# A change to a kernel

A Trainium2 kernel in Tile for eight cores. Each change is traced through the code before it is run; then its result is given, and at the end why.

## The inputs

From the reference program:

~~~python
kernel_name = 'mk_cond_seq_d2_seqx_r4_95e627'
~~~

The reference program's inputs, by name, type and shape, before any split over the cores:

~~~text
x: bfloat16 [4, 512, 288]
cond_1152: bfloat16 [4, 288]
L0_cond_w_adaln: bfloat16 [288, 1728]
L0_cond_b_adaln: bfloat16 [1728]
L0_cond_w_qkv: bfloat16 [288, 864]
L0_cond_b_qkv: bfloat16 [864]
L0_cond_w_proj: bfloat16 [288, 288]
L0_cond_b_proj: bfloat16 [288]
L0_cond_w_gate: bfloat16 [288, 4]
L0_cond_w1: bfloat16 [4, 288, 1152]
L0_cond_b1: bfloat16 [4, 1152]
L0_cond_w2: bfloat16 [4, 1152, 288]
L0_cond_b2: bfloat16 [4, 288]
L1_cond_P: bfloat16 [288, 64]
L1_cond_W: bfloat16 [2016, 288]
L1_cond_b: bfloat16 [2016]
~~~

## The kernel

This version passes the check below.

~~~python
import concourse.bass as bass
import concourse.tile as tile
from concourse import mybir
F32 = mybir.dt.float32
BF = mybir.dt.bfloat16
U32 = mybir.dt.uint32
I32 = mybir.dt.int32
ALU = mybir.AluOpType
ACTF = mybir.ActivationFunctionType
AX = mybir.AxisListType
C = 288
NH = 16
HD = 18
NE = 4
HID = 1152
NCHOL = (6, 4)
NSIGN = (14, 6)
WARM1 = 12
CUT = 6
NSQ = 5
def input_shard_spec():
    return {
        "x": (("core_a", "core_b"), None, None),
        "cond_1152": (("core_a", "core_b"), None),
    }
def kernel(tc, ins, outs):
    nc = tc.nc
    pid = nc.partition_id()
    half = pid % 2
    x = ins["x"]
    cond = ins["cond_1152"]
    w_ad, b_ad = ins["L0_cond_w_adaln"], ins["L0_cond_b_adaln"]
    w_qkv, b_qkv = ins["L0_cond_w_qkv"], ins["L0_cond_b_qkv"]
    w_proj, b_proj = ins["L0_cond_w_proj"], ins["L0_cond_b_proj"]
    w_gate = ins["L0_cond_w_gate"]
    w1, b1, w2, b2 = ins["L0_cond_w1"], ins["L0_cond_b1"], ins["L0_cond_w2"], ins["L0_cond_b2"]
    P, W, bW = ins["L1_cond_P"], ins["L1_cond_W"], ins["L1_cond_b"]
    out = outs[0]
    V, A, G, T, SY = nc.vector, nc.scalar, nc.gpsimd, nc.tensor, nc.sync
    from contextlib import ExitStack
    with ExitStack() as st:
        cp = st.enter_context(tc.sbuf_pool(name="const", bufs=1))
        wk = st.enter_context(tc.sbuf_pool(name="work", bufs=2))
        ptp = st.enter_context(tc.sbuf_pool(name="pt", bufs=6))
        hp = st.enter_context(tc.sbuf_pool(name="hmid", bufs=2))
        psS = st.enter_context(tc.psum_pool(name="psS", bufs=2))
        psA = st.enter_context(tc.psum_pool(name="psA", bufs=1))
        psO = st.enter_context(tc.psum_pool(name="psO", bufs=1))
        psQ = st.enter_context(tc.psum_pool(name="psQ", bufs=1))
        psE = st.enter_context(tc.psum_pool(name="psE", bufs=1))
        dp = st.enter_context(tc.tile_pool(name="dram", bufs=1, space=bass.MemoryType.DRAM))
        def S_tile(shape, dt, name):
            return psS.tile(shape, dt, name=name, tag="S")
        def A_tile(shape, dt, name):
            return psA.tile(shape, dt, name=name, tag="A")
        _cache = {}
        def one(shape, dt=F32, name=None):
            if name not in _cache:
                _cache[name] = cp.tile(shape, dt, name=name)
            return _cache[name]
        def O_tile(shape, dt, name):
            return psO.tile(shape, dt, name=name, tag="O")
        def E_tile(shape, dt, name):
            return psE.tile(shape, dt, name=name, tag="E")
        x_sb = one([128, 4, C], BF, "x_sb")
        xin = x[0, :, :]
        wad = one([97, 3, 6 * C], BF, "wad")
        wad_src = w_ad.rearrange("(c p) n -> p c n", p=96)
        c_col = one([96, 3], BF, "c_col")
        c_bc = one([128, C], BF, "c_bc")
        wq_sb = one([128, 2, 3 * C], BF, "wq_sb")
        wq3 = one([128, 2, 72], BF, "wq3")
        wv3 = one([32, C], BF, "wv3")
        brow = one([1, 3 * C], BF, "brow")
        p_sb = one([96, 3, 64], BF, "p_sb")
        wq_src = w_qkv[0:256, :].rearrange("(c p) n -> p c n", p=128)
        A.dma_start(out=x_sb[:, 0:2, :], in_=xin[bass.ds(half * 256, 256), :].rearrange("(t p) c -> p t c", p=128))
        A.dma_start(out=x_sb[:, 2:4, :], in_=xin[bass.ds((1 - half) * 256, 256), :].rearrange("(t p) c -> p t c", p=128))
        SY.dma_start(out=c_col[:], in_=cond.rearrange("o (c p) -> p (o c)", p=96), allow_slow_non_contiguous=True)
        SY.dma_start(out=p_sb[:], in_=P.rearrange("(c p) d -> p c d", p=96))
        SY.dma_start(out=wad[0:96, :, 0:576], in_=wad_src[:, :, 0:576])
        SY.dma_start(out=wad[96:97, 2, :], in_=b_ad[None, :])
        SY.dma_start(out=brow[:], in_=b_qkv[None, :])
        SY.dma_start(out=wq_sb[:, :, 0:576], in_=wq_src[:, :, 0:576])
        for j in range(4):
            SY.dma_start(out=wq3[32 * j:32 * j + 32, :, :],
                         in_=w_qkv[256:288, 0:576].rearrange("p (k n) -> p k n", k=2)[:, :, 72 * j:72 * j + 72])
        SY.dma_start(out=wq_sb[:, :, 576:864], in_=wq_src[:, :, 576:864])
        SY.dma_start(out=wv3[:], in_=w_qkv[256:288, 576:864])
        bv_bc = one([128, C], BF, "bv_bc")
        SY.dma_start(out=bv_bc[:], in_=b_qkv[None, 576:864].to_broadcast([128, C]))
        SY.dma_start(out=c_bc[:], in_=cond[0:1, :].to_broadcast([128, C]))
        w_sb = one([126, 16, C], BF, "w_sb")
        SY.dma_start(out=w_sb[:], in_=W.rearrange("(p c) k -> p c k", p=126))
        bW_sb = one([126, 16], BF, "bW_sb")
        SY.dma_start(out=bW_sb[:], in_=bW.rearrange("(p c) -> p c", p=126))
        SY.dma_start(out=wad[0:96, :, 576:], in_=wad_src[:, :, 576:])
        wp_sb = one([96, 3, C], BF, "wp_sb")
        SY.dma_start(out=wp_sb[:], in_=w_proj.rearrange("(g p) c -> p g c", p=96))
        bp_row = one([1, C], BF, "bp_row")
        SY.dma_start(out=bp_row[:], in_=b_proj[None, :])
        wg_sb = one([128, 3, NE], BF, "wg_sb")
        SY.dma_start(out=wg_sb[:, 0:2, :], in_=w_gate[0:256, :].rearrange("(c p) e -> p c e", p=128))
        SY.dma_start(out=wg_sb[0:32, 2, :], in_=w_gate[256:288, :])
        w1_sb = one([128, NE, 2, HID], BF, "w1_sb")
        w1c = one([128, NE, 3, 128], BF, "w1c")
        w2_sb = one([128, NE, 9, C], BF, "w2_sb")
        b1_row = one([36, 128], BF, "b1_row")
        SY.dma_start(out=b1_row[:], in_=b1.rearrange("e (t p) -> (e t) p", p=128))
        b2_sb = one([NE, C], BF, "b2_sb")
        SY.dma_start(out=b2_sb[:], in_=b2[:, :])
        w1c_src = w1[:, 256:288, :].rearrange("e p (t c) -> p e t c", c=128)
        for rg, ts in ((0, (0, 2)), (1, (1, 3)), (2, (4, 6)), (3, (5, 7))):
            for sl, t in enumerate(ts):
                SY.dma_start(out=w1c[32 * rg:32 * rg + 32, :, sl, :], in_=w1c_src[:, :, t, :])
        SY.dma_start(out=w1c[0:32, :, 2, :], in_=w1c_src[:, :, 8, :])
        def load_experts(es):
            for e in es:
                SY.dma_start(out=w1_sb[:, e], in_=w1[e, 0:256, :].rearrange("(c p) h -> p c h", p=128))
                SY.dma_start(out=w2_sb[:, e], in_=w2[e].rearrange("(t p) c -> p t c", p=128))
        load_experts((0, 1))
        idb = one([128, 128], BF, "idb")
        G.memset(idb[:], 0.0)
        G.affine_select(out=idb[:], in_=idb[:], compare_op=ALU.not_equal, fill=1.0, base=0, pattern=[[-1, 128]], channel_multiplier=1)
        ones = one([128, 128], BF, "ones")
        V.memset(ones[:], 1.0)
        onef = one([128, 1], F32, "onef")
        V.memset(onef[:], 1.0)
        mhalf = one([128, 4], F32, "mhalf")
        V.memset(mhalf[:], -0.5)
        econ = one([128, 2], F32, "econ")
        V.memset(econ[:], 2.718281828459045)
        ok = one([128, 4], F32, "ok")
        V.memset(ok[:], 1.0)
        wqk = one([128, 2, 2, NH, 32], BF, "wqk")
        wqk3 = one([128, 2, 4, 32], BF, "wqk3")
        V.memset(wqk[:], 0.0)
        V.memset(wqk3[:], 0.0)
        va = one([128, 4, NH, HD + 1], BF, "va")
        V.memset(va[:], 1.0)
        bpad = one([1, 2, NH, 32], BF, "bpad")
        G.memset(bpad[:], 0.0)
        G.memset(bpad[:, 1, :, HD:HD + 1], 1.0)
        scol = one([97, 3], BF, "scol")
        V.memset(scol[:], 1.0)
        td = one([1, 1], F32, "td")
        A.activation(td[:], onef[0:1, :], ACTF.Tanh)
        th = one([96, 3], F32, "th")
        A.activation(th[:], c_col[:], ACTF.Tanh, scale=0.5)
        t2 = one([96, 3], F32, "t2")
        def chain_setup():
            idf = one([64, 64], F32, "idf")
            G.memset(idf[:], 0.0)
            G.affine_select(out=idf[:], in_=idf[:], compare_op=ALU.not_equal, fill=1.0, base=0, pattern=[[-1, 64]], channel_multiplier=1)
            nmask = one([64, 2, 64], F32, "nmask")
            G.memset(nmask[:], 0.0)
            for i in range(2):
                G.affine_select(out=nmask[:, i, :], in_=nmask[:, i, :], compare_op=ALU.is_ge, fill=-1.0, base=0, pattern=[[-1, 64]], channel_multiplier=1)
            g_ps = psQ.tile([64, 64], F32, name="g_ps", tag="Q")
            for c in range(3):
                T.matmul(g_ps[:], lhsT=p_sb[:, c, :], rhs=p_sb[:, c, :], start=(c == 0), stop=(c == 2))
            GI = one([64, 128], F32, "GI")
            V.tensor_copy(out=GI[:, 0:64], in_=g_ps[:])
            V.tensor_copy(out=GI[:, 64:128], in_=idf[:])
            pt_ps = psQ.tile([64, C], BF, name="pt_ps", tag="Q")
            for c in range(3):
                T.transpose(pt_ps[:, c * 96:(c + 1) * 96], p_sb[:, c, :], idb[0:96, 0:96])
            GB = one([64, 128], BF, "GB")
            V.tensor_copy(out=GB[:, 0:64], in_=g_ps[:])
            V.tensor_copy(out=GB[:, 64:128], in_=idf[:])
            pT = one([64, C], F32, "pT")
            V.tensor_copy(out=pT[:], in_=pt_ps[:])
        chain_setup()
        KS = (96, 96, 97)
        def mod_cols(ps, col, v):
            for cc in range(2):
                for k in range(3):
                    T.matmul(ps[:, col + cc:col + cc + 1], lhsT=wad[0:KS[k], k, v * C + cc * 128: v * C + cc * 128 + 128],
                             rhs=scol[0:KS[k], k:k + 1], start=(k == 0), stop=(k == 2))
            for k in range(3):
                for j in range(4):
                    T.matmul(ps[32 * j:32 * j + 32, col + 2:col + 3], lhsT=wad[0:KS[k], k, v * C + 256: v * C + 288],
                             rhs=scol[0:KS[k], k:k + 1], start=(k == 0), stop=(k == 2), tile_position=(0, 32 * j))
        def stats(src, mv, ve, rstd, t0, n):
            for t in range(t0, t0 + n):
                bs = wk.tile([128, 6], F32, name="bs", tag="bs")
                V.bn_stats(out=bs[:], in_=src[:, t, :])
                V.bn_aggr(out=mv[:, t, :], in_=bs[:])
            V.tensor_scalar(out=ve[:, t0:t0 + n], in0=mv[:, t0:t0 + n, 1], scalar1=1e-6, scalar2=None, op0=ALU.add)
            G.tensor_tensor(out=rstd[:, t0:t0 + n], in0=ve[:, t0:t0 + n], in1=mhalf[:, 0:n], op=ALU.pow)
        def normalize(src, xh, mv, rstd, t):
            V.tensor_scalar(out=xh[:, t, 0:256], in0=src[:, t, 0:256], scalar1=mv[:, t, 0:1], scalar2=rstd[:, t:t + 1], op0=ALU.subtract, op1=ALU.mult)
            V.tensor_scalar(out=xh[:, t, 256:384].rearrange("p (r c) -> p r c", r=4),
                            in0=src[:, t, 256:288].unsqueeze(1).to_broadcast([128, 4, 32]),
                            scalar1=mv[:, t, 0:1], scalar2=rstd[:, t:t + 1], op0=ALU.subtract, op1=ALU.mult)
        def modulate(dst, c, ps, m, act):
            if act:
                A.activation(dst[:, c, :], ps, ACTF.Identity, scale=m[:, 3 + c:4 + c], bias=m[:, c:c + 1])
            else:
                V.tensor_scalar(out=dst[:, c, :], in0=ps, scalar1=m[:, 3 + c:4 + c], scalar2=m[:, c:c + 1], op0=ALU.mult, op1=ALU.add)
        xh1 = one([128, 4, 384], BF, "xh1")
        mv1 = one([128, 4, 2], F32, "mv1")
        ve1 = one([128, 4], F32, "ve1")
        rstd1 = one([128, 4], F32, "rstd1")
        m1 = one([128, 6], F32, "m1")
        bcol = one([128, 8], F32, "bcol")
        xmT = one([128, 3, 512], BF, "xmT")
        with tc.manual_schedule(engines={mybir.EngineType.DVE}):
            stats(x_sb, mv1, ve1, rstd1, 0, 2)
            stats(x_sb, mv1, ve1, rstd1, 2, 2)
            V.scalar_tensor_tensor(out=t2[:], in0=th[:], scalar=1.0, in1=c_col[:], op0=ALU.add, op1=ALU.mult)
            V.tensor_scalar(out=scol[0:96, :], in0=t2[:], scalar1=0.5, scalar2=None, op0=ALU.mult)
            normalize(x_sb, xh1, mv1, rstd1, 0)
            normalize(x_sb, xh1, mv1, rstd1, 1)
            m1_ps = A_tile([128, 6], F32, "m1_ps")
            mod_cols(m1_ps, 0, 0)
            mod_cols(m1_ps, 3, 1)
            V.tensor_copy(out=bpad[:, :, :, 0:HD], in_=brow[:, 0:576].rearrange("p (k h d) -> p k h d", k=2, d=HD))
            normalize(x_sb, xh1, mv1, rstd1, 2)
            V.tensor_copy(out=m1[:, 0:3], in_=m1_ps[:, 0:3])
            V.tensor_scalar(out=m1[:, 3:6], in0=m1_ps[:, 3:6], scalar1=1.0, scalar2=None, op0=ALU.add)
            normalize(x_sb, xh1, mv1, rstd1, 3)
            tp = S_tile([128, 4, 512], BF, "tp1")
            for t in range(4):
                for c in range(3):
                    T.transpose(tp[:, c, t * 128:(t + 1) * 128], xh1[:, t, c * 128:(c + 1) * 128], idb[:])
            bc_ps = A_tile([128, 8], F32, "bc_ps")
            for k in range(2):
                for g in range(4):
                    T.matmul(bc_ps[:, k * 4 + g:k * 4 + g + 1], lhsT=bpad[0:1, k, 4 * g:4 * g + 4, :].rearrange("p h d -> p (h d)"),
                             rhs=ones[0:1, 0:1], start=True, stop=True)
            V.tensor_copy(out=bcol[:], in_=bc_ps[:])
            V.tensor_copy(out=wqk3[:, :, :, 0:HD], in_=wq3[:].rearrange("p k (h d) -> p k h d", d=HD))
            for c in range(3):
                modulate(xmT, c, tp[:, c, :], m1, c == 1)
        for c in range(2):
            G.tensor_copy(out=wqk[:, c, :, :, 0:HD], in_=wq_sb[:, c, 0:576].rearrange("p (k h d) -> p k h d", k=2, d=HD))
        kT = one([128, 4, 512], BF, "kT")
        qT = one([128, 4, 256], BF, "qT")
        def qk_proj(pr, k, n, dst):
            ks = S_tile([128, 2, 512], F32, "ks")
            for b in range(2):
                g = 2 * pr + b
                for c in range(2):
                    T.matmul(ks[:, b, 0:n], lhsT=wqk[:, c, k, 4 * g:4 * g + 4, :].rearrange("p h d -> p (h d)"), rhs=xmT[:, c, 0:n], start=(c == 0), stop=False)
            for b in range(2):
                g = 2 * pr + b
                r = slice(32 * g, 32 * g + 32)
                T.matmul(ks[:, b, 0:n], lhsT=wqk3[r, k, :, :].rearrange("p h d -> p (h d)"), rhs=xmT[r, 2, 0:n], start=False, stop=True, tile_position=(32 * g, 0))
            for b in range(2):
                g = 2 * pr + b
                if b == 0 or pr == 1:
                    V.tensor_scalar(out=dst[:, g, :], in0=ks[:, b, 0:n], scalar1=bcol[:, 4 * k + g:4 * k + g + 1], scalar2=None, op0=ALU.add)
                else:
                    A.activation(dst[:, g, :], ks[:, b, 0:n], ACTF.Identity, bias=bcol[:, 4 * k + g:4 * k + g + 1])
        qk_proj(0, 1, 512, kT)
        qk_proj(0, 0, 256, qT)
        for t in range(4):
            vs = (A_tile if t % 2 else O_tile)([128, C], F32, "vs")
            for c in range(2):
                T.matmul(vs[:], lhsT=xmT[:, c, t * 128:(t + 1) * 128], rhs=wq_sb[:, c, 576:864], start=(c == 0), stop=False)
            T.matmul(vs[:], lhsT=xmT[0:32, 2, t * 128:(t + 1) * 128], rhs=wv3[:], start=False, stop=True)
            V.tensor_tensor(out=va[:, t, :, 0:HD], in0=vs[:].rearrange("p (h d) -> p h d", d=HD), in1=bv_bc[:].rearrange("p (h d) -> p h d", d=HD), op=ALU.add)
        qk_proj(1, 1, 512, kT)
        qk_proj(1, 0, 256, qT)
        SCALE = HD ** -0.5
        wpg = one([96, 3, C], BF, "wpg")
        bpg = one([1, C], BF, "bpg")
        def true_max():
            mxs = one([128, 2, NH], F32, "mxs")
            for t in range(2):
                for h in range(NH):
                    r = slice(32 * (h % 4), 32 * (h % 4) + 32)
                    sq = S_tile([128, 512], F32, "sq")
                    T.matmul(sq[:], lhsT=qT[r, h // 4, t * 128:(t + 1) * 128], rhs=kT[r, h // 4, :], start=True, stop=True, tile_position=(32 * (h % 4), 0))
                    V.tensor_reduce(out=mxs[:, t, h:h + 1], in_=sq[:], axis=AX.X, op=ALU.max)
            nm = one([128, 2, NH], BF, "nm")
            V.tensor_scalar(out=nm[:], in0=mxs[:], scalar1=-1.0, scalar2=None, op0=ALU.mult)
            nmT = one([NH, 256], BF, "nmT")
            np_ = A_tile([NH, 256], BF, "nm_ps")
            for t in range(2):
                T.transpose(np_[:, t * 128:(t + 1) * 128], nm[:, t, :], idb[:])
            V.tensor_copy(out=nmT[:], in_=np_[:])
            for h in range(NH):
                p0 = 32 * (h % 4) + HD
                SY.dma_start(out=qT[p0:p0 + 1, h // 4, :], in_=nmT[h:h + 1, :])
        x2 = [one([128, 1, C], F32, "x2_%d" % t) for t in range(2)]
        def att_steps(robust):
            ops = [None, None]
            steps = [(t, g, hh) for t in range(2) for g in range(4) for hh in range(2)]
            pts = {}
            def scores(i):
                t, g, hh = steps[i]
                sp = S_tile([128, 2, 512], F32, "sp")
                for kc in range(4):
                    for b in range(2):
                        j = 2 * hh + b
                        r = slice(32 * j, 32 * j + 32)
                        T.matmul(sp[:, b, kc * 128:(kc + 1) * 128], lhsT=kT[r, g, kc * 128:(kc + 1) * 128], rhs=qT[r, g, t * 128:t * 128 + 128], start=True, stop=True, tile_position=(32 * j, 0))
                pt = ptp.tile([128, 2, 512], BF, name="pt", tag="pt")
                A.activation(pt[:], sp[:], ACTF.Exp, scale=SCALE)
                pts[i] = pt
            def weigh(i):
                t, g, hh = steps[i]
                if i % 8 == 0:
                    ops[t] = O_tile([128, NH, HD + 1], F32, "op%d" % t)
                for b in range(2):
                    h = 4 * g + 2 * hh + b
                    for kc in range(4):
                        T.matmul(ops[t][:, h, :], lhsT=pts[i][:, b, kc * 128:kc * 128 + 128], rhs=va[:, kc, h, :],
                                 start=(i % 8 == 0 and b == 0 and kc == 0), stop=(i % 8 == 7 and b == 1 and kc == 3))
            scores(0)
            scores(1)
            for i in range(16):
                if i + 2 < 16:
                    scores(i + 2)
                weigh(i)
                if i == 7:
                    post(ops[0], 0, robust)
            if not robust:
                gd = one([1, 1], BF, "gd")
                A.activation(gd[:], pts[15][0:1, 0, 0:1], ACTF.Gelu_apprx_tanh)
            post(ops[1], 1, robust)
        def post(op, t, robust):
            rl = wk.tile([128, NH], F32, name="rl", tag="rl")
            V.reciprocal(out=rl[:], in_=op[:, :, HD])
            ob = wk.tile([128, C], BF, name="ob", tag="ob")
            V.tensor_tensor(out=ob[:].rearrange("p (h d) -> p h d", d=HD), in0=op[:, :, 0:HD], in1=rl[:].unsqueeze(2).to_broadcast([128, NH, HD]), op=ALU.mult)
            if not robust:
                l = one([128, 2, NH], F32, "l")
                V.tensor_copy(out=l[:, t, :], in_=op[:, :, HD])
            ot_ps = A_tile([96, 3, 128], BF, "ot_ps")
            for c in range(3):
                T.transpose(ot_ps[:, c, :], ob[:, c * 96:(c + 1) * 96], idb[:])
            oT = wk.tile([96, 3, 128], BF, name="oT", tag="oT")
            V.tensor_copy(out=oT[:], in_=ot_ps[:])
            yp = A_tile([128, C], F32, "yp")
            for c in range(3):
                T.matmul(yp[:], lhsT=oT[:, c, :], rhs=wpg[:, c, :], start=(c == 0), stop=False)
            T.matmul(yp[:], lhsT=ones[0:1, 0:128], rhs=bpg[:], start=False, stop=True)
            V.tensor_tensor(out=x2[t][:, 0, :], in0=yp[:], in1=x_sb[:, t, :], op=ALU.add)
            ln2(t)
            gates(t)
        def softmax_ok():
            l = one([128, 2, NH], F32, "l")
            lo = one([128, 2, NH], F32, "lo")
            V.tensor_scalar(out=lo[:], in0=l[:], scalar1=1e-30, scalar2=None, op0=ALU.is_gt)
            V.scalar_tensor_tensor(out=lo[:], in0=l[:], scalar=1e30, in1=lo[:], op0=ALU.is_lt, op1=ALU.mult)
            ls = one([128, 1], F32, "ls")
            V.tensor_reduce(out=ls[:], in_=lo[:], axis=AX.XY, op=ALU.add)
            V.tensor_scalar(out=ok[:, 0:1], in0=ls[:], scalar1=2.0 * NH - 0.5, scalar2=None, op0=ALU.is_gt)
        def mod_row(v, name):
            ps = E_tile([128, C], F32, name + "_ps")
            for k in range(3):
                T.matmul(ps[:], lhsT=scol[0:KS[k], k:k + 1].to_broadcast([KS[k], 128]), rhs=wad[0:KS[k], k, v * C:(v + 1) * C], start=(k == 0), stop=(k == 2))
            t = one([128, C], F32, name)
            V.tensor_copy(out=t[:], in_=ps[:])
            return t
        def prep():
            gm = mod_row(2, "gm")
            G.tensor_tensor(out=wpg[:], in0=wp_sb[:], in1=gm[0:96, :].unsqueeze(1).to_broadcast([96, 3, C]), op=ALU.mult)
            G.tensor_tensor(out=bpg[:], in0=bp_row[:], in1=gm[0:1, :], op=ALU.mult)
            m2_ps = E_tile([128, 6], F32, "m2_ps")
            mod_cols(m2_ps, 0, 3)
            mod_cols(m2_ps, 3, 4)
            m2 = one([128, 6], F32, "m2")
            V.tensor_copy(out=m2[:, 0:3], in_=m2_ps[:, 0:3])
            V.tensor_scalar(out=m2[:, 3:6], in0=m2_ps[:, 3:6], scalar1=1.0, scalar2=None, op0=ALU.add)
            gl = mod_row(5, "gl")
            b1_ps = E_tile([128, 36], BF, "b1_ps")
            T.transpose(b1_ps[:], b1_row[:], idb[0:36, 0:36])
            b1f = one([128, 36], F32, "b1f")
            V.tensor_copy(out=b1f[:], in_=b1_ps[:])
            return m2, gl, b1f
        xnT = [one([128, 3, 128], BF, "xnT%d" % t) for t in range(2)]
        cw = [one([128, NE], F32, "cw%d" % t) for t in range(2)]
        acc = [one([128, C], F32, "acc%d" % t) for t in range(2)]
        def ln2(t):
            xh2 = wk.tile([128, 1, 384], BF, name="xh2", tag="xh2")
            mv2 = wk.tile([128, 1, 2], F32, name="mv2", tag="mv2")
            ve2 = wk.tile([128, 1], F32, name="ve2", tag="ve2")
            rstd2 = wk.tile([128, 1], F32, name="rstd2", tag="rstd2")
            stats(x2[t], mv2, ve2, rstd2, 0, 1)
            normalize(x2[t], xh2, mv2, rstd2, 0)
            tp = A_tile([128, 3, 128], BF, "tp2")
            for c in range(3):
                T.transpose(tp[:, c, :], xh2[:, 0, c * 128:(c + 1) * 128], idb[:])
            for c in range(3):
                modulate(xnT[t], c, tp[:, c, :], m2, t == 1 and c == 1)
        def gates(t):
            def w(shape, name, dt=F32):
                return wk.tile(shape, dt, name=name, tag=name)
            def b4(ap):
                return ap.to_broadcast([128, NE])
            lg_ps = A_tile([128, NE], F32, "lg_ps")
            for c in range(2):
                T.matmul(lg_ps[:], lhsT=xnT[t][:, c, :], rhs=wg_sb[:, c, :], start=(c == 0), stop=False)
            T.matmul(lg_ps[:], lhsT=xnT[t][0:32, 2, :], rhs=wg_sb[0:32, 2, :], start=False, stop=True)
            lg = w([128, NE], "lg")
            V.tensor_copy(out=lg[:], in_=lg_ps[:])
            mx = w([128, 2], "mx")
            eq = w([128, 2, NE], "eq")
            lg2 = w([128, NE], "lg2")
            V.tensor_reduce(out=mx[:, 0:1], in_=lg[:], axis=AX.X, op=ALU.max)
            V.tensor_tensor(out=eq[:, 0], in0=lg[:], in1=b4(mx[:, 0:1]), op=ALU.is_equal)
            V.scalar_tensor_tensor(out=lg2[:], in0=eq[:, 0], scalar=-1e30, in1=lg[:], op0=ALU.mult, op1=ALU.add)
            V.tensor_reduce(out=mx[:, 1:2], in_=lg2[:], axis=AX.X, op=ALU.max)
            V.tensor_tensor(out=eq[:, 1], in0=lg2[:], in1=b4(mx[:, 1:2]), op=ALU.is_equal)
            dd = w([128, 1], "dd")
            V.tensor_tensor(out=dd[:], in0=mx[:, 1:2], in1=mx[:, 0:1], op=ALU.subtract)
            ed = w([128, 1], "ed")
            G.tensor_tensor(out=ed[:], in0=econ[:, 0:1], in1=dd[:], op=ALU.pow)
            gg = w([128, 2], "gg")
            den = w([128, 1], "den")
            V.tensor_scalar(out=den[:], in0=ed[:], scalar1=1.0, scalar2=None, op0=ALU.add)
            V.reciprocal(out=gg[:, 0:1], in_=den[:])
            V.tensor_tensor(out=gg[:, 1:2], in0=ed[:], in1=gg[:, 0:1], op=ALU.mult)
            cwa = w([128, NE], "cwa")
            V.tensor_scalar(out=cwa[:], in0=eq[:, 0], scalar1=gg[:, 0:1], scalar2=None, op0=ALU.mult)
            V.scalar_tensor_tensor(out=cw[t][:], in0=eq[:, 1], scalar=gg[:, 1:2], in1=cwa[:], op0=ALU.mult, op1=ALU.add)
            cwh = w([128, NE], "cwh", BF)
            V.tensor_copy(out=cwh[:], in_=cw[t][:])
            ct_ps = A_tile([NE, 128], BF, "ct_ps")
            T.transpose(ct_ps[:], cwh[:], idb[:])
            cwT = w([NE, 128], "cwT", BF)
            V.tensor_copy(out=cwT[:], in_=ct_ps[:])
            b2p = A_tile([128, C], F32, "b2p")
            T.matmul(b2p[:], lhsT=cwT[:], rhs=b2_sb[:], start=True, stop=True)
            V.tensor_copy(out=acc[t][:], in_=b2p[:])
        RG = {0: (0, 0), 2: (0, 1), 1: (1, 0), 3: (1, 1), 4: (2, 0), 6: (2, 1), 5: (3, 0), 7: (3, 1), 8: (0, 2)}
        x3 = [one([128, C], F32, "x3_%d" % t) for t in range(2)]
        yb = [one([128, C], F32, "yb%d" % t) for t in range(2)]
        def expert(e, t):
            hT = hp.tile([128, 9, 128], BF, name="hT", tag="hT")
            for t0, n in ((0, 4), (4, 4), (8, 1)):
                hs = S_tile([128, 2, 512], F32, "hs")
                def o(i):
                    return hs[:, i % 2, (i // 2) * 128:(i // 2) * 128 + 128]
                for i in range(n):
                    for c in range(2):
                        T.matmul(o(i), lhsT=w1_sb[:, e, c, (t0 + i) * 128:(t0 + i + 1) * 128], rhs=xnT[t][:, c, :], start=(c == 0 and i < 2), stop=False)
                for i in range(n):
                    rg, sl = RG[t0 + i]
                    r = slice(32 * rg, 32 * rg + 32)
                    T.matmul(o(i), lhsT=w1c[r, e, sl, :], rhs=xnT[t][r, 2, :], start=False, stop=(i >= 2 or n == 1), tile_position=(32 * rg, 0))
                for i in range(n):
                    f = e * 9 + t0 + i
                    A.activation(hT[:, t0 + i, :], o(i), ACTF.Gelu_apprx_tanh, bias=b1f[:, f:f + 1])
            eo = (O_tile if e % 2 else A_tile)([128, C], F32, "eo")
            for k in range(9):
                T.matmul(eo[:], lhsT=hT[:, k, :], rhs=w2_sb[:, e, k, :], start=(k == 0), stop=(k == 8))
            if e < NE - 1:
                V.scalar_tensor_tensor(out=acc[t][:], in0=eo[:], scalar=cw[t][:, e:e + 1], in1=acc[t][:], op0=ALU.mult, op1=ALU.add)
            else:
                tmp = wk.tile([128, C], F32, name="tmp", tag="tmp")
                V.scalar_tensor_tensor(out=tmp[:], in0=eo[:], scalar=cw[t][:, e:e + 1], in1=gl[:], op0=ALU.mult, op1=ALU.mult)
                V.tensor_tensor(out=x3[t][:], in0=tmp[:], in1=yb[t][:], op=ALU.add)
            if e == NE - 2:
                t1_ = wk.tile([128, C], F32, name="t1_", tag="t1_")
                V.tensor_tensor(out=t1_[:], in0=acc[t][:], in1=gl[:], op=ALU.mult)
                V.tensor_tensor(out=yb[t][:], in0=t1_[:], in1=x2[t][:, 0, :], op=ALU.add)
        def skew():
            tb = one([128, C], F32, "tb")
            A.activation(tb[:], c_bc[:], ACTF.Tanh, scale=0.5)
            tb2 = one([128, C], F32, "tb2")
            V.scalar_tensor_tensor(out=tb2[:], in0=tb[:], scalar=1.0, in1=c_bc[:], op0=ALU.add, op1=ALU.mult)
            sbc = one([128, C], F32, "sbc")
            V.tensor_scalar(out=sbc[:], in0=tb2[:], scalar1=0.5, scalar2=None, op0=ALU.mult)
            prod = one([126, 4, C], F32, "prod")
            v_sb = one([126, 16], F32, "v_sb")
            for c in range(16):
                G.tensor_tensor(out=prod[:, c % 4, :], in0=w_sb[:, c, :], in1=sbc[0:126, :], op=ALU.mult)
                V.tensor_reduce(out=v_sb[:, c:c + 1], in_=prod[:, c % 4, :], axis=AX.X, op=ALU.add)
            vb = one([126, 16], F32, "vb")
            V.tensor_tensor(out=vb[:], in0=v_sb[:], in1=bW_sb[:], op=ALU.add)
            vd = dp.tile([2112, 1], F32, name="vd")
            zt = one([1, 96], F32, "zt")
            G.memset(zt[:], 0.0)
            SY.dma_start(out=vd[0:1, :].rearrange("a b -> b a"), in_=zt[:, 0:1])
            SY.dma_start(out=vd[2017:2112, :].rearrange("a b -> b a"), in_=zt[:, 0:95])
            SY.dma_start(out=vd[1:2017, :].rearrange("(p c) o -> p (c o)", p=126), in_=vb[:])
            load_experts((2, 3))
            ii = one([64, 1], F32, "ii")
            G.iota(ii[:], pattern=[[0, 1]], base=0, channel_multiplier=1, allow_small_or_imprecise_dtypes=True)
            i2 = one([64, 1], F32, "i2")
            G.tensor_scalar(out=i2[:], in0=ii[:], scalar1=-0.5, scalar2=62.5, op0=ALU.mult, op1=ALU.add)
            i3 = one([64, 1], F32, "i3")
            G.tensor_tensor(out=i3[:], in0=i2[:], in1=ii[:], op=ALU.mult)
            idx = one([64, 1], U32, "idx")
            G.tensor_copy(out=idx[:], in_=i3[:])
            au = one([64, 64], F32, "au")
            G.indirect_dma_start(out=au[:], out_offset=None, in_=vd[:], in_offset=bass.IndirectOffsetOnAxis(ap=idx[:, 0:1], axis=0))
        T2 = one([96, 3, C], BF, "T2")
        VS = one([64, C], BF, "VS")
        def small(a, b, col, tol, shape):
            d = wk.tile(shape, F32, name="sd", tag="sd%d" % col)
            if b is not None:
                V.tensor_tensor(out=d[:], in0=a, in1=b, op=ALU.subtract)
                a = d[:]
            d2 = wk.tile(shape, F32, name="sd2", tag="se%d" % col)
            r = wk.tile([64, 1], F32, name="sr", tag="sr")
            V.tensor_tensor_reduce(out=d2[:], in0=a, in1=a, scale=1.0, scalar=0.0, op0=ALU.mult, op1=ALU.add, accum_out=r[:])
            V.tensor_scalar(out=ok[0:64, col:col + 1], in0=r[:], scalar1=tol, scalar2=None, op0=ALU.is_lt)
        def basis(robust):
            nchol, nsign = ((0, 64), (0, 64)) if robust else (NCHOL, NSIGN)
            GI, GB, pT, idf, nmask = (one(None, None, n) for n in ("GI", "GB", "pT", "idf", "nmask"))
            junk = one([64, 64], F32, "junk")
            dinv = one([64, 1], F32, "dinv")
            def diag_of(K):
                q = wk.tile([64, 1], F32, name="q", tag="q")
                V.tensor_tensor_reduce(out=junk[:], in0=K, in1=idf[:], scale=1.0, scalar=0.0, op0=ALU.mult, op1=ALU.add, accum_out=q[:])
                return q
            q = diag_of(GI[:, 0:64])
            V.reciprocal(out=dinv[:], in_=q[:])
            KX = GI if robust else GB
            for it in range(sum(nchol)):
                low = it < nchol[0]
                dt = BF if low else F32
                nN = wk.tile([64, 64], dt, name="nN", tag="nN%d" % low)
                V.scalar_tensor_tensor(out=nN[:], in0=KX[:, 0:64], scalar=dinv[:, 0:1], in1=nmask[:, 0, :], op0=ALU.mult, op1=ALU.mult)
                z = psQ.tile([64, 128], F32, name="z", tag="Q")
                T.matmul(z[:], lhsT=nN[:], rhs=KX[:], start=True, stop=True)
                if it > 0:
                    q = diag_of(KX[:, 0:64])
                    V.reciprocal(out=dinv[:], in_=q[:])
                low = it + 1 < nchol[0]
                KXn = wk.tile([64, 128], BF if low else F32, name="KX", tag="KX%d" % low)
                V.tensor_tensor(out=KXn[:], in0=z[:], in1=GI[:], op=ALU.add)
                KXo, KX = KX, KXn
            if not robust:
                small(KX[:, 64:128], KXo[:, 64:128], 1, 1e-6, [64, 64])
            q = diag_of(KX[:, 0:64])
            rs = one([64, 1], F32, "rs")
            G.tensor_tensor(out=rs[:], in0=q[:], in1=mhalf[0:64, 0:1], op=ALU.pow)
            WT = one([64, 64], F32, "WT")
            V.tensor_scalar(out=WT[:], in0=KX[:, 64:128], scalar1=rs[:, 0:1], scalar2=None, op0=ALU.mult)
            w_ps = psQ.tile([64, 64], F32, name="w_ps", tag="Q")
            T.transpose(w_ps[:], WT[:], idf[:])
            Wm = one([64, 64], F32, "Wm")
            V.tensor_copy(out=Wm[:], in_=w_ps[:])
            q1_ps = psQ.tile([64, 2, 64], F32, name="q1_ps", tag="Q")
            T.matmul(q1_ps[:, 0, :], lhsT=pT[:, 0:64], rhs=Wm[:], start=True, stop=True)
            T.matmul(q1_ps[:, 1, :], lhsT=Wm[:], rhs=pT[:, 0:64], start=True, stop=True)
            QQ = one([64, 2, 64], F32, "QQ")
            V.tensor_copy(out=QQ[:], in_=q1_ps[:])
            v0_ps = psQ.tile([64, C], F32, name="v0_ps", tag="Q")
            T.matmul(v0_ps[:], lhsT=Wm[:], rhs=pT[:], start=True, stop=True)
            V0 = one([64, C], F32, "V0")
            V.tensor_copy(out=V0[:], in_=v0_ps[:])
            def sign_d(K):
                q = diag_of(K)
                sg = wk.tile([64, 1], F32, name="sg", tag="sg")
                V.tensor_scalar(out=sg[:], in0=q[:], scalar1=0.0, scalar2=2.0, op0=ALU.is_ge, op1=ALU.mult)
                D = wk.tile([64, 1], F32, name="D", tag="D")
                V.scalar_tensor_tensor(out=D[:], in0=sg[:], scalar=-1.0, in1=q[:], op0=ALU.add, op1=ALU.add)
                V.reciprocal(out=dinv[:], in_=D[:])
                return sg
            K2 = QQ
            if not robust:
                K2 = one([64, 2, 64], BF, "QB")
                V.tensor_copy(out=K2[:], in_=QQ[:])
            sign_d(QQ[:, 0, :])
            for it in range(sum(nsign)):
                low = it < nsign[0]
                lt = wk.tile([64, 2, 64], BF if low else F32, name="lt", tag="lt%d" % low)
                V.scalar_tensor_tensor(out=lt[:], in0=K2[:], scalar=dinv[:, 0:1], in1=nmask[:], op0=ALU.mult, op1=ALU.mult)
                z = psQ.tile([64, 2, 64], F32, name="z2", tag="Q")
                T.matmul(z[:, 0, :], lhsT=lt[:, 1, :], rhs=K2[:, 0, :], start=True, stop=True)
                T.matmul(z[:, 1, :], lhsT=lt[:, 0, :], rhs=K2[:, 1, :], start=True, stop=True)
                if it > 0:
                    sign_d(K2[:, 0, :])
                low = it + 1 < nsign[0]
                K2n = wk.tile([64, 2, 64], BF if low else F32, name="K2", tag="K2%d" % low)
                V.tensor_tensor(out=K2n[:], in0=z[:], in1=QQ[:], op=ALU.add)
                K2o, K2 = K2, K2n
            if not robust:
                small(K2[:], K2o[:], 2, 1e-6, [64, 2, 64])
            sg = sign_d(K2[:, 0, :])
            sS = one([64, 1], F32, "sS")
            V.tensor_scalar(out=sS[:], in0=sg[:], scalar1=-1.0, scalar2=1.0, op0=ALU.mult, op1=ALU.add)
            V.tensor_scalar(out=VS[:], in0=V0[:], scalar1=sS[:, 0:1], scalar2=None, op0=ALU.mult)
        def rotation(robust):
            nsq = 14 if robust else NSQ
            idf, nmask, au = (one(None, None, n) for n in ("idf", "nmask", "au"))
            aus = one([64, 64], F32, "aus")
            V.scalar_tensor_tensor(out=aus[:], in0=au[:], scalar=-(2.0 ** -nsq), in1=nmask[:, 0, :], op0=ALU.mult, op1=ALU.mult)
            at_ps = E_tile([64, 64], F32, "at_ps")
            T.transpose(at_ps[:], aus[:], idf[:])
            X = one([64, 64], F32, "X")
            nX = one([64, 64], F32, "nX")
            V.scalar_tensor_tensor(out=X[:], in0=at_ps[:], scalar=-1.0, in1=aus[:], op0=ALU.mult, op1=ALU.add)
            V.scalar_tensor_tensor(out=nX[:], in0=aus[:], scalar=-1.0, in1=at_ps[:], op0=ALU.mult, op1=ALU.add)
            def mm_e(l, r, name, n=64):
                ps = E_tile([64, n], F32, name)
                T.matmul(ps[:], lhsT=l, rhs=r, start=True, stop=True)
                return ps
            X2 = one([64, 64], F32, "X2")
            V.tensor_copy(out=X2[:], in_=mm_e(nX[:], X[:], "x2p")[:])
            if not robust:
                small(X2[:], None, 3, 1.0 / 64, [64, 64])
            x3p = mm_e(nX[:], X2[:], "x3p")
            X3 = one([64, 64], F32, "X3")
            nX3 = one([64, 64], F32, "nX3")
            V.tensor_scalar(out=nX3[:], in0=x3p[:], scalar1=-1.0, scalar2=None, op0=ALU.mult)
            V.tensor_copy(out=X3[:], in_=x3p[:])
            def poly(name, coefs):
                p_ = one([64, 64], F32, name)
                V.tensor_scalar(out=p_[:], in0=coefs[0][1], scalar1=coefs[0][0], scalar2=None, op0=ALU.mult)
                for cf, m in coefs[1:]:
                    V.scalar_tensor_tensor(out=p_[:], in0=m, scalar=cf, in1=p_[:], op0=ALU.mult, op1=ALU.add)
                return p_
            B2 = poly("B2", [(1 / 720, idf[:]), (1 / 5040, X[:]), (1 / 40320, X2[:]), (1 / 362880, X3[:])])
            B1 = poly("B1", [(1 / 6, idf[:]), (1 / 24, X[:]), (1 / 120, X2[:])])
            B0 = poly("B0", [(1.0, idf[:]), (1.0, X[:]), (0.5, X2[:])])
            C1 = one([64, 64], F32, "C1")
            V.tensor_tensor(out=C1[:], in0=mm_e(nX3[:], B2[:], "t1p")[:], in1=B1[:], op=ALU.add)
            RR = wk.tile([64, 2, 64], F32, name="RR", tag="RR")
            V.tensor_tensor(out=RR[:, 0, :], in0=mm_e(nX3[:], C1[:], "t2p")[:], in1=B0[:], op=ALU.add)
            rt_ps = E_tile([64, 64], F32, "rt_ps")
            T.transpose(rt_ps[:], RR[:, 0, :], idf[:])
            V.tensor_copy(out=RR[:, 1, :], in_=rt_ps[:])
            for it in range(nsq):
                rp = E_tile([64, 2, 64], F32, "rp")
                T.matmul(rp[:, 0, :], lhsT=RR[:, 1, :], rhs=RR[:, 0, :], start=True, stop=True)
                T.matmul(rp[:, 1, :], lhsT=RR[:, 0, :], rhs=RR[:, 1, :], start=True, stop=True)
                if it < nsq - 1:
                    RR = wk.tile([64, 2, 64], F32, name="RR", tag="RR")
                    V.tensor_copy(out=RR[:], in_=rp[:])
            RTI = one([64, 64], BF, "RTI")
            V.tensor_tensor(out=RTI[:], in0=rp[:, 1, :], in1=idf[:], op=ALU.subtract)
        def combine():
            RTI = one(None, None, "RTI")
            y_ps = E_tile([64, C], F32, "y_ps")
            T.matmul(y_ps[:], lhsT=RTI[:], rhs=VS[:], start=True, stop=True)
            y_sb = one([64, C], BF, "y_sb")
            V.tensor_copy(out=y_sb[:], in_=y_ps[:])
            for c in range(3):
                t2_ps = E_tile([96, C], F32, "t2_ps")
                T.matmul(t2_ps[:], lhsT=VS[:, c * 96:(c + 1) * 96], rhs=y_sb[:], start=True, stop=True)
                V.tensor_copy(out=T2[:, c, :], in_=t2_ps[:])
        fin = [one([128, C], BF, "fin%d" % t) for t in range(2)]
        every = [one([128, 8, C], BF, "every%d" % t) for t in range(2)]
        dst = out.rearrange("b (h t p) c -> p (b h) t c", h=2, t=2)
        def tail(t):
            x3b = wk.tile([128, C], BF, name="x3b", tag="x3b")
            V.tensor_copy(out=x3b[:], in_=x3[t][:])
            tp = S_tile([96, 3, 128], BF, "tp3")
            for c in range(3):
                T.transpose(tp[:, c, :], x3b[:, c * 96:(c + 1) * 96], idb[:])
            xT = wk.tile([96, 3, 128], BF, name="xT", tag="xT")
            V.tensor_copy(out=xT[:], in_=tp[:])
            fp = A_tile([128, C], F32, "fp")
            for c in range(3):
                T.matmul(fp[:], lhsT=xT[:, c, :], rhs=T2[:, c, :], start=(c == 0), stop=(c == 2))
            V.tensor_tensor(out=fin[t][:], in0=fp[:], in1=x3[t][:], op=ALU.add)
        def gather(t):
            with tc.collective(replica_groups=[list(range(8))], shared_outs=[every[t][:]], sems=1) as cc:
                (recv,) = cc.sems
                cc.remote_dma_broadcast_einops(every[t][:], fin[t][:], remote_sem=recv, repeat="R p f -> S p R f")
                cc.wait_inc(recv, 16, acquire=[every[t][:]])
            SY.dma_start(out=dst[:, :, t, :], in_=every[t][:])
        def main(robust):
            if robust:
                true_max()
            basis(robust)
            if not robust:
                skew()
            att_steps(robust)
            rotation(robust)
            combine()
            for e, t in ORDER[:CUT]:
                expert(e, t)
        ORDER = [(e, t) for t in range(2) for e in range(NE)]
        m2, gl, b1f = prep()
        main(False)
        softmax_ok()
        ok_ps = psQ.tile([1, 4], F32, name="ok_ps", tag="Q")
        T.matmul(ok_ps[:], lhsT=onef[:], rhs=ok[:], start=True, stop=True)
        okn = one([1, 1], F32, "okn")
        V.tensor_reduce(out=okn[:], in_=ok_ps[:], axis=AX.X, op=ALU.add)
        bad = one([1, 1], I32, "bad")
        V.tensor_scalar(out=bad[:], in0=okn[:], scalar1=511.5, scalar2=None, op0=ALU.is_lt)
        rv = nc.values_load(bad[0:1, 0:1], min_val=0, max_val=1)
        with tc.If(rv > 0):
            main(True)
        tail(0)
        gather(0)
        for e, t in ORDER[CUT:]:
            expert(e, t)
        tail(1)
        gather(1)
~~~

## The check

Each version is built for the chip and then run in the instruction-level simulator with its race detector on. The run must end, and the outputs must be finite and agree with the reference within bounds. A version can fail by a data race, a semaphore race, a deadlock, NaN or inf, wrong values, a read of memory that it has not written, or a refusal by the build. The simulator fills memory that was never written with NaN and refuses most reads of bytes that still belong to an earlier tile. Tile gives a tile its slot at its first write; tiles of one tag take their slots in the order in which the code first writes them, while other ready work may be reordered; a deadlock over slots is found when the kernel is built.

## Change 1, to the kernel above

~~~diff
--- before.py
+++ after.py
@@ -18,6 +18,205 @@
 WARM1 = 12
 CUT = 6
 NSQ = 5
+class _Op:
+    __slots__ = ("eng", "call", "kind", "cost", "deps", "succ", "prio", "done", "start", "idx", "cols", "dma", "order", "nm")
+class Planner:
+    ENG = {"PE": 0, "ACT": 1, "DVE": 2, "POOL": 3, "SP": 4}
+    def __init__(self, nc):
+        self.ops = []
+        self.live = True
+        self.acc = {}
+        self.tags = {}
+        self.known = {}
+        self.real = {"PE": nc.tensor, "ACT": nc.scalar, "DVE": nc.vector, "POOL": nc.gpsimd, "SP": nc.sync}
+    def proxy(self, eng):
+        planner = self
+        class Proxy:
+            def __getattr__(self, m):
+                fn = getattr(planner.real[eng], m)
+                def call(*a, **kw):
+                    if not planner.live:
+                        return fn(*a, **kw)
+                    planner.add(eng, fn, m, a, kw)
+                return call
+        return Proxy()
+    @staticmethod
+    def region(ap):
+        t = ap.tensor
+        pat = ap.ap
+        if "DRAM" in str(ap.space).upper() or not isinstance(ap.offset, int):
+            return (t.name, 0, 1 << 30, 0, 1 << 30)
+        pstr = pat[0][0]
+        if pstr == 0:
+            return (t.name, 0, 1 << 30, 0, 1 << 30)
+        p0, f0 = ap.offset // pstr, ap.offset % pstr
+        hi = f0 + sum(s * (n - 1) for s, n in pat[1:] if s > 0) + 1
+        return (t.name, p0, p0 + pat[0][1], f0, hi)
+    def add(self, eng, fn, m, a, kw):
+        op = _Op()
+        op.eng, op.call, op.kind, op.idx = eng, (fn, a, kw), m, len(self.ops)
+        op.deps, op.succ, op.done, op.start, op.prio = {}, [], None, None, 0.0
+        outs = [kw[k] for k in ("out", "accum_out") if k in kw and kw[k] is not None]
+        rest = list(a)
+        if "out" not in kw:
+            outs.append(rest.pop(0))
+        ins = [v for v in rest + [v for k, v in kw.items() if k not in ("out", "accum_out")] if hasattr(v, "tensor") and hasattr(v, "offset")]
+        if "in_offset" in kw:
+            ins.append(kw["in_offset"].ap)
+        op.nm = getattr(outs[0].tensor, "source_name", None) or outs[0].tensor.name
+        self.cost(op, outs, ins, kw)
+        for ap in outs + ins:
+            self.slot(op, ap)
+        for ap in ins:
+            self.touch(op, ap, False)
+        for ap in outs:
+            self.touch(op, ap, True)
+        self.ops.append(op)
+    def slot(self, op, ap):
+        t = ap.tensor
+        tag = getattr(t, "tag", None)
+        if tag is None or t.name in self.known:
+            return
+        self.known[t.name] = tag
+        bufs = t.tag_meta.bufs or 1
+        hist = self.tags.setdefault(tag, [])
+        if len(hist) >= bufs:
+            for o, w, r in self.acc.get(hist[-bufs], []):
+                self.dep(op, o, "war")
+        if hist:
+            first = self.acc[hist[-1]][0][0]
+            op.deps.setdefault(first, 0.0)
+        hist.append(t.name)
+    def dep(self, op, o, kind):
+        if o is op:
+            return
+        if o.dma:
+            lat = 0.0
+        elif o.eng == op.eng and (o.eng == "PE" or kind != "raw"):
+            lat = 0.0
+        elif o.eng == op.eng:
+            lat = 120.0
+        else:
+            lat = {"PE": 230.0, "DVE": 130.0, "ACT": 140.0, "POOL": 130.0, "SP": 100.0}[o.eng]
+        key = lat if not (lat == 0.0 and o.eng == op.eng and kind != "raw" and not o.dma) else -1.0
+        if op.deps.get(o, -2.0) < key:
+            op.deps[o] = key
+    def touch(self, op, ap, write):
+        name, p0, p1, f0, f1 = reg = self.region(ap)
+        psum = "PSUM" in str(ap.space).upper()
+        hist = self.acc.setdefault(name, [])
+        for o, w, r in hist:
+            if not (write or w):
+                continue
+            same = psum and write and w and o.eng == "PE" and op.eng == "PE"
+            if same or (r[1] < p1 and p0 < r[2] and r[3] < f1 and f0 < r[4]):
+                self.dep(op, o, "raw" if (w and not write) else "war")
+        if write:
+            hist[:] = [h for h in hist if not (h[2][1] >= p0 and h[2][2] <= p1 and h[2][3] >= f0 and h[2][4] <= f1) or h[0].eng == "PE" or psum]
+        hist.append((op, write, reg))
+    def cost(self, op, outs, ins, kw):
+        def n(ap):
+            k = 1
+            for s in ap.shape[1:]:
+                k *= s
+            return k
+        N = max([n(outs[0])] + [n(i) for i in ins if op.eng != "PE"])
+        op.dma, op.cols = 0.0, 0.0
+        if "dma_start" in op.kind:
+            op.dma = outs[0].nbytes() / 0.335
+            op.cost = {"SP": 379.0, "ACT": 60.0, "POOL": 900.0}[op.eng]
+        elif op.eng == "PE":
+            f32 = "float32" in str(ins[0].dtype)
+            rows = ins[0].shape[0]
+            cols = n(outs[0])
+            op.cols = cols * (4 if f32 else 1) * (0.5 if kw.get("tile_position", (0, 0)) != (0, 0) or rows <= 32 else 1.0)
+            op.cost = None
+        elif op.eng == "ACT":
+            op.cost = 55.0 + N * 0.833
+        elif op.eng == "DVE":
+            two = op.kind in ("scalar_tensor_tensor",)
+            op.cost = 70.0 + N * (1.3 if two else 1.04)
+            if op.kind == "memset":
+                op.cost = 30.0 + N * 0.26
+        else:
+            op.cost = 60.0 + N * (1.0 if op.kind in ("tensor_copy", "memset") else 1.9)
+            if kw.get("op") is not None and "pow" in str(kw.get("op")):
+                op.cost = 560.0 + 50.0 * N
+    def plan(self, warm_at=None, hold=110.0):
+        ops = self.ops
+        for op in ops:
+            for d in op.deps:
+                d.succ.append(op)
+        for op in reversed(ops):
+            c = op.cost if op.cost is not None else max(30.0, op.cols / 1.6)
+            tail = 0.0
+            for s in op.succ:
+                l = max(0.0, s.deps[op])
+                tail = max(tail, s.prio + l + (2000.0 + op.dma if op.dma else 0.0))
+            op.prio = tail + c
+        wait = {op: len(op.deps) for op in ops}
+        ready = {e: [] for e in self.ENG}
+        for op in ops:
+            if not wait[op]:
+                ready[op.eng].append(op)
+        free = {e: 0.0 for e in self.ENG}
+        fifo = 0.0
+        tick_len = 8192 / 2.4
+        tick, counted, warm, seq = 0, 0.0, False, []
+        rdy = {}
+        def ready_at(op):
+            if op not in rdy:
+                rdy[op] = max([max(0.0, l) + d.done for d, l in op.deps.items()] + [0.0])
+            return rdy[op]
+        left = len(ops)
+        while left:
+            best = None
+            for e, cand in ready.items():
+                if cand:
+                    t = max(free[e], min(ready_at(o) for o in cand))
+                    if best is None or t < best[0]:
+                        best = (t, e)
+            t, e = best
+            cand = [o for o in ready[e] if ready_at(o) <= t + (0.0 if e == "SP" else hold)]
+            now = [o for o in cand if ready_at(o) <= t]
+            op = max(cand, key=lambda o: (o.prio, -o.idx))
+            if op not in now:
+                alt = max(now, key=lambda o: (o.prio, -o.idx))
+                dur = alt.cost if alt.cost is not None else max(30.0, alt.cols / 1.6)
+                if t + dur <= ready_at(op) or op.prio - alt.prio < 200.0:
+                    op = alt
+            ready[e].remove(op)
+            start = max(t, ready_at(op))
+            cost = op.cost
+            if cost is None:
+                k = int(start // tick_len)
+                if k != tick:
+                    warm = counted >= 3060 and k == tick + 1
+                    tick, counted = k, 0.0
+                cost = max(24.0 if op.cols > 1 else 22.0, op.cols / (1.95 if warm else 1.2))
+                counted += op.cols
+            op.start = start
+            free[e] = start + cost
+            if op.dma:
+                s = max(start + 1100.0, fifo)
+                fifo = s + op.dma
+                op.done = fifo + 950.0
+            else:
+                op.done = start + cost
+            seq.append(op)
+            left -= 1
+            for s in op.succ:
+                wait[s] -= 1
+                if not wait[s]:
+                    ready[s.eng].append(s)
+        self.ops, self.acc, self.tags, self.known = [], {}, {}, {}
+        seq.sort(key=lambda o: o.start)
+        self.seq = seq
+        return seq
+    def issue(self):
+        for op in self.plan():
+            fn, a, kw = op.call
+            fn(*a, **kw)
 def input_shard_spec():
     return {
         "x": (("core_a", "core_b"), None, None),
@@ -36,7 +235,8 @@
     w1, b1, w2, b2 = ins["L0_cond_w1"], ins["L0_cond_b1"], ins["L0_cond_w2"], ins["L0_cond_b2"]
     P, W, bW = ins["L1_cond_P"], ins["L1_cond_W"], ins["L1_cond_b"]
     out = outs[0]
-    V, A, G, T, SY = nc.vector, nc.scalar, nc.gpsimd, nc.tensor, nc.sync
+    pl = Planner(nc)
+    V, A, G, T, SY = (pl.proxy(e) for e in ("DVE", "ACT", "POOL", "PE", "SP"))
     from contextlib import ExitStack
     with ExitStack() as st:
         cp = st.enter_context(tc.sbuf_pool(name="const", bufs=1))
@@ -205,7 +405,7 @@
         m1 = one([128, 6], F32, "m1")
         bcol = one([128, 8], F32, "bcol")
         xmT = one([128, 3, 512], BF, "xmT")
-        with tc.manual_schedule(engines={mybir.EngineType.DVE}):
+        if True:
             stats(x_sb, mv1, ve1, rstd1, 0, 2)
             stats(x_sb, mv1, ve1, rstd1, 2, 2)
             V.scalar_tensor_tensor(out=t2[:], in0=th[:], scalar=1.0, in1=c_col[:], op0=ALU.add, op1=ALU.mult)
@@ -436,13 +636,15 @@
                 hs = S_tile([128, 2, 512], F32, "hs")
                 def o(i):
                     return hs[:, i % 2, (i // 2) * 128:(i // 2) * 128 + 128]
-                for i in range(n):
-                    for c in range(2):
-                        T.matmul(o(i), lhsT=w1_sb[:, e, c, (t0 + i) * 128:(t0 + i + 1) * 128], rhs=xnT[t][:, c, :], start=(c == 0 and i < 2), stop=False)
-                for i in range(n):
-                    rg, sl = RG[t0 + i]
-                    r = slice(32 * rg, 32 * rg + 32)
-                    T.matmul(o(i), lhsT=w1c[r, e, sl, :], rhs=xnT[t][r, 2, :], start=False, stop=(i >= 2 or n == 1), tile_position=(32 * rg, 0))
+                for i0 in range(0, n, 2):
+                    pair = range(i0, min(n, i0 + 2))
+                    for i in pair:
+                        for c in range(2):
+                            T.matmul(o(i), lhsT=w1_sb[:, e, c, (t0 + i) * 128:(t0 + i + 1) * 128], rhs=xnT[t][:, c, :], start=(c == 0), stop=False)
+                    for i in pair:
+                        rg, sl = RG[t0 + i]
+                        r = slice(32 * rg, 32 * rg + 32)
+                        T.matmul(o(i), lhsT=w1c[r, e, sl, :], rhs=xnT[t][r, 2, :], start=False, stop=True, tile_position=(32 * rg, 0))
                 for i in range(n):
                     f = e * 9 + t0 + i
                     A.activation(hT[:, t0 + i, :], o(i), ACTF.Gelu_apprx_tanh, bias=b1f[:, f:f + 1])
@@ -680,6 +882,9 @@
         V.tensor_reduce(out=okn[:], in_=ok_ps[:], axis=AX.X, op=ALU.add)
         bad = one([1, 1], I32, "bad")
         V.tensor_scalar(out=bad[:], in0=okn[:], scalar1=511.5, scalar2=None, op0=ALU.is_lt)
+        with tc.manual_schedule():
+            pl.issue()
+        pl.live = False
         rv = nc.values_load(bad[0:1, 0:1], min_val=0, max_val=1)
         with tc.If(rv > 0):
             main(True)
~~~

### Trace

1. Hunks in order.
 - Hunk 1 adds `_Op` and `Planner`, pure Python that records calls, builds dependences per tensor name and tag, list-schedules them and replays them.
 - Hunk 2 makes `V, A, G, T, SY` proxies.
 - Hunk 3 swaps the DVE `manual_schedule` for `if True:`.
 - Hunk 4 pairs the matmuls in `expert` and changes `start`/`stop` on `hs` (tag S, two banks per tile).
 - Hunk 5 issues the plan under `tc.manual_schedule()` before `values_load` and sets `pl.live = False`.

2. Does any instruction escape recording and run too early? Up to `pl.issue()`, instructions go through V, A, G, T, SY only. `nc.partition_id()` comes before them and depends on none. `nc.values_load(bad...)`, the `tc.If` body and both `gather` calls come after the issue, when `planner.live` is False and `return fn(*a, **kw)` calls directly. So `bad` has its writer traced before its read.

3. Are operands classified correctly? With `out=` in kw, outs holds out and `accum_out`; otherwise `outs.append(rest.pop(0))` takes the first positional. `V.memset(ones[:], 1.0)`, `A.activation(td[:], onef[0:1, :], ...)`, `T.matmul(ps, lhsT=, rhs=)` and `G.iota(ii[:], ...)` all put the destination first. Pointer scalars such as `scalar1=mv[:, t, 0:1]`, and `bias=`, have `tensor` and `offset`, so they become reads. The indirect load's index is added by `kw["in_offset"].ap`, and `vd[:]` is a read through `in_`. In `small`, `accum_out=r[:]` is an output. Nothing read is missed.

4. Is `region` ever too small? p0 and f0 come from offset divided by the row step; hi sums `s * (n - 1)` over positive steps, a bounding interval. Broadcast steps of 0 add nothing, correctly. For `wqk[:, c, :, :, 0:HD]` the interval spans the used range. A bounding box can only add dependences. DRAM tensors get the whole range, so the three `vd` writes and the indirect read keep their order.

5. Can pruning in `touch` lose an edge? A write drops entries lying inside its box. Each dropped entry overlaps it, so `self.dep` was already called on it, and a later accessor reaches it through this write. In-place operations such as `lo` put the read in first and then the write; `if o is op: return` avoids a self-edge. `first = self.acc[hist[-1]][0][0]` may then be a later writer, which is still earlier in index, so there is no cycle.

6. Does the replay respect edges? An op enters `ready` only when `wait[s]` reaches 0, and its start is at least `ready_at`, which uses `max(0.0, l) + d.done`. Every done exceeds its start, since PE cost is at least 22 and the other costs are positive. Hence sorting by start is topological, ties included. `now` cannot be empty, because t is at least the smallest `ready_at` in the chosen list.

7. Slots: can the replay deadlock? Tag A, bufs 1: `m1_ps` and then `bc_ps`. On the first write of `bc_ps`, `hist[-1]` is `m1_ps`, and edges go to all its recorded accessors, among them the copies to `m1`, which are recorded earlier. Tag S, bufs 2: `scores(2)` gets edges to the accessors of `sp` 0, whose `Exp` was recorded inside `scores(0)`. Tag O: `op1` is first written in `weigh(8)`, after `post(ops[0], 0, robust)` at i == 7. In the last trips of the Cholesky loop, `KX0` holds KXo and KX, two live of two; the two-trips-older tile has had its final read recorded. Edges to `first` keep first writes of a tag in code order. Under an in-order schedule every slot wait therefore points to something earlier in the issue sequence.

8. Do tags collide across pools, since `self.tags` is keyed by tag? Const names such as `l`, `lo`, `rs`, `sS`, `X` and work tags such as `q`, `sg`, `D`, `RR` do not coincide. The attributes `tag`, `tag_meta.bufs` and `nbytes()` belong to the builder and are not printed.

9. Accumulation groups: can reordering interleave PE writes in a bank? `same` makes every PE write to one PSUM tile depend on every other, and PE entries are never pruned. `op%d`, with one start over 64 matmuls, stays in order. Two live tiles share no bank.

10. Hunk 4, with n = 4. For i = 0, 1: bank 0 columns 0–127, bank 1 columns 0–127, main c = 0 start True, c = 1; then tails with rg from RG. For i = 2: `start=(c == 0)` clears bank 0's bits. Does this spoil i = 0? The PSUM page of the Trainium skill says the clear takes bits, not data, and i = 0 received its tail before. Its data stands and no further matmul adds to it. For i = 3, bank 1 likewise. The last trip, t0 = 8, n = 1: `range(0, 1)`, one group, start and stop, legal.

11. Row tiles: bank 0 gets t0 and t2, both rg 0; bank 1 gets t1 and t3, both rg 1; the second block gets rg 2 and rg 3. No two different 32-row tiles write one bank of one `hs`. The full-row matmul of i = 2 also needs row group 0, which the tail of i = 0 used, and the tail of i = 1 sits between; matmuls complete in program order.

12. May ACT read `o(0)` while PE writes `o(2)` in the same bank? The planner adds no edge by bank, so the Gelu may be issued between the pairs. In either issue order Tile's bank-level tracking serialises the two engines, so there is no collision. The case of `m1_ps[:, 0:3]` read beside columns 3–5 closes the same way.

13. Is the removed DVE `manual_schedule` needed? Its ops are recorded and later ordered for every engine by `with tc.manual_schedule():`. Semaphores remain Tile's.

14. Weighing: no failing place was found. The riskiest new access is the first write of a reused PSUM slot in planned order, closed by `for o, w, r in self.acc.get(hist[-bufs], [])` together with the `first` edge. The remaining doubt is the builder attributes in step 8 and Tile's handling of tiles created long before their first write. The forecast is a pass.

Verdict before the run: it passes the check (chance of passing: 84 in 100).

### Result

The version deadlocked.

~~~text
concourse.bass_interp.DeadlockException: Deadlock detected!
Tile hT_555 (needed by I-1626, InstActivation from kernel.py::219) is waiting for a slot of tag 'hT' (without tag= or offset=, a tile's tag is its name) of pool 'hmid' (bufs=2); all of that tag's slots are held by hT_544, hT_549.
If the tiles on a line above must be live at the same time, raise bufs= for their tag or give some of them another tag.
Core 0, ins I-1627, InstMatmult from kernel.py::219 deadlocked waiting for instruction I-1626, InstActivation from kernel.py::219 to complete in instruction I-1627
Core 0, ins I-1628, InstMatmult from kernel.py::219 deadlocked waiting for instruction I-1627, InstMatmult from kernel.py::219 to start in instruction I-1628
Core 0, ins I-1632, InstMatmult from kernel.py::219 deadlocked waiting for instruction I-1630, InstMatmult fro
~~~

## Trying a fix

The message says that `Activation` I-1626 needs a slot for `hT_555` while `hT_544` and `hT_549` hold both; matmul I-1627 waits for it. `slot` gives edges only to the op recorded first on a tile and returns at once for later ones. The Gelus of one `hT` write disjoint columns, so the second and later ones have no slot edge and the second to eighth may be issued before `hT_544`'s last `eo` matmul; PE then likely waits in order ahead of that matmul. The planner's `slot` set this off. This repair makes the recorded first access the issued first one. Pruning can also change `self.acc[...][0][0]`, so the op is kept in `known`. `GB` reads `g_ps` after `pt_ps` is recorded, a reader `slot` cannot see; it is moved up.

~~~diff
--- before.py
+++ after.py
@@ -76,7 +76,12 @@
         t = ap.tensor
         tag = getattr(t, "tag", None)
-        if tag is None or t.name in self.known:
+        if tag is None:
             return
-        self.known[t.name] = tag
+        if t.name in self.known:
+            opener = self.known[t.name]
+            if opener is not op:
+                op.deps.setdefault(opener, 0.0)
+            return
+        self.known[t.name] = op
         bufs = t.tag_meta.bufs or 1
         hist = self.tags.setdefault(tag, [])
@@ -85,5 +90,5 @@
                 self.dep(op, o, "war")
         if hist:
-            first = self.acc[hist[-1]][0][0]
+            first = self.known[hist[-1]]
             op.deps.setdefault(first, 0.0)
         hist.append(t.name)
@@ -363,10 +368,10 @@
             V.tensor_copy(out=GI[:, 0:64], in_=g_ps[:])
             V.tensor_copy(out=GI[:, 64:128], in_=idf[:])
+            GB = one([64, 128], BF, "GB")
+            V.tensor_copy(out=GB[:, 0:64], in_=g_ps[:])
+            V.tensor_copy(out=GB[:, 64:128], in_=idf[:])
             pt_ps = psQ.tile([64, C], BF, name="pt_ps", tag="Q")
             for c in range(3):
                 T.transpose(pt_ps[:, c * 96:(c + 1) * 96], p_sb[:, c, :], idb[0:96, 0:96])
-            GB = one([64, 128], BF, "GB")
-            V.tensor_copy(out=GB[:, 0:64], in_=g_ps[:])
-            V.tensor_copy(out=GB[:, 64:128], in_=idf[:])
             pT = one([64, C], F32, "pT")
             V.tensor_copy(out=pT[:], in_=pt_ps[:])
~~~

Every access of a tile now follows its recorded first access, which carries the slot edges, so each slot wait points to something earlier in the issue sequence. The new edges go only to earlier recorded ops, so they form no cycle, and no tile or byte is added. The plan shifts, because later DMAs into one constant tile follow the first. A fault hidden behind the build's deadlock, in the paired `hs` groups or the `If` join, remains possible but less likely than a pass. Chance of passing: 80 in 100.

The patched version passed the check.

The run bears out that ordering each access behind its tile's recorded first one ends the deadlock, though the change of `first` and the move of `GB` were in the same run; the patched version was not run on a chip. The patch cures the fault, but it also orders single-slot constant tiles, which needed nothing. It gives up planning a tile's disjoint writes ahead of its first. Giving every access the slot edges in `slot` would be another way, which was not run. Moving `GB` was not tested alone.

## Why change 1 failed

The rule, from the check's text: a tile takes its slot at its first write, whichever write is issued first. Before the change Tile ordered the `hT` activations itself; only the early DVE block stood under `manual_schedule`. With `tc.manual_schedule()` round `pl.issue()`, the planned order is replayed as it stands, so the planner has to record every edge that a slot needs.

On a chip. The build stops while the instructions are being ordered, so no program exists and nothing reaches a chip.

The trace in hindsight. Step 7 went wrong: "Edges to `first` keep first writes of a tag in code order." Its conclusion, that every slot wait points to something earlier in the issue sequence, falls with it. It assumed that the operation recorded first for a tile is also issued first. It tried tags A, S, O and KX. PSUM tiles written by the tensor engine are chained by `same` in `touch`, and KX is written whole by one instruction, so none could show the gap. `hT`, with two slots, nine disjoint writes and six `expert` calls recorded before the issue, was never visited.

The early return at `t.name in self.known`, read beside the overlap test in `touch`, shows the missing edges. Step 6 was right that recorded edges are respected, but the needed edge was never recorded. Step 14 came near with "the first write of a reused PSUM slot", but `hT` is an SBUF tile, and the slot edges that it named go only to the first recorded access.

Step 7 also did not visit tag Q, where `GB` reads `g_ps` after the first write of `pt_ps` is recorded. No run showed a deadlock there; the patched version moves that read up.

To carry over. When a hand-made planner reorders recorded instructions over rotating tiles and the planned order is replayed as it stands under `tc.manual_schedule()`, check a tile filled by several disjoint writes: each of them, not only the first recorded one, should be ordered, directly or through another operation, after the last uses of the tile whose slot it takes and after the first write of the tag's preceding tile.
